# A change to a kernel

A Trainium2 kernel in raw Bass. Each change is traced through the code before it is run; then its result is given, and at the end why.

## The inputs

The reference program's inputs, by name, type and shape:

~~~text
L0_attn_x: float32 [32, 256, 128]
L0_attn_Wq: float32 [128, 128]
L0_attn_bq: float32 [128]
L0_attn_Wk: float32 [128, 128]
L0_attn_bk: float32 [128]
L0_attn_Wv: float32 [128, 128]
L0_attn_bv: float32 [128]
L0_attn_Wo: float32 [128, 128]
L0_attn_bo: float32 [128]
L0_attn_prior_lambda: float32 []
L0_ffn_gate_w: float32 [12, 128]
L0_ffn_expert_bias: float32 [12]
L0_ffn_w1: float32 [8, 256, 128]
L0_ffn_w2: float32 [8, 128, 256]
~~~

## The kernel

This version passes the check below. Parts that the changes do not touch are left out, as marked.

~~~python
from contextlib import ExitStack
import concourse.bass as bass
from concourse import mybir
F32 = mybir.dt.float32
F32R = mybir.dt.float32r
BF16 = mybir.dt.bfloat16
I32 = mybir.dt.int32
ALU = mybir.AluOpType
ACT = mybir.ActivationFunctionType
AX = mybir.AxisListType
P = 128
def wait(eng, sem, value):
    if not (isinstance(value, int) and value <= 0):
        eng.wait_ge(sem, value)
def alone(eng, waits_met):
    eng.sem_inc(waits_met, 1)
def bc(ap, axis, n):
    ap = ap.unsqueeze(axis)
    shape = list(ap.shape)
    shape[axis] = n
    return ap.broadcast_to(shape)
def build(nc, x, wq, bq, wk, bk, wv, bv, wo, bo, lam, gate, ebias, w1, w2, ident, tri, prior, out, reach):
    N, D = x.shape
    E = gate.shape[1]
    FE = w1.shape[1] // 256
    L = prior.shape[0]
    H, HD = 16, 8
    TILES = N // P
    NBATCH = N // L
    G, J = 4, 4
    KT = L // P
    QSCALE = float(HD) ** -0.5
    EPS = 1e-5
    LOWEST = -3.0e38
    SEG = ((0, 8), (8, 8), (16, 16), (32, 16), (48, 16), (0, 16), (16, 16), (32, 16), (48, 8), (56, 8))
    NSEG = len(SEG)
    HALF = 5
    TS = max(n for _, n in SEG)
    GS = 256
    groups = [(2 * n * P + FE * (GS - 1)) // GS for _, n in SEG]
    NG = max(groups)
    SLOTS = NG * GS
    FAR = float(8 * SLOTS)
    MAGIC = float(2 ** 23)
    WE = 1024
    RX, RY = 6, 4
    reach += reach % 2
    WIDE = 32 + 2 * reach
    assert reach <= L // 2 - 32
    def through(counts):
        total = [0]
        for c in counts:
            total.append(total[-1] + c)
        return total
    G0 = through(groups)
    T0 = through(n for _, n in SEG)
    K0 = through(n // 4 for _, n in SEG)
    PHASES = {3: (2, 3), 5: (3, 4), 10: (4, 5), 17: (5, 6), 25: (6, 7), 29: (7, 8)}
    ADDS = {-1: (0, 4, 8), 1: (1, 0, 8), 5: (2, 4, 8), 6: (2, 8, 12), 7: (2, 12, 16),
            29: (6, 0, 4), 30: (6, 4, 12), 31: (6, 12, 16)}
    for first, q in ((10, 3), (17, 4), (23, 5)):
        for i in range(4):
            ADDS[first + i] = (q, 4 * i, 4 * i + 4)
    def landed(q):
        return sum(32 * SEG[i][1] for i in range(q % 2, q + 1, 2))
    assert D == P and FE * 256 == w1.shape[1] and KT == 2 and G * J == H and E == 12 and FE == 8
    sizes = sorted(set(groups))
    xg_all = {(n, i): nc.dram_tensor(f"xg{n}_{i}", (n * GS, 2 * D), BF16).ap() for n in sizes for i in range(2)}
    yg_all = {(n, i): nc.dram_tensor(f"yg{n}_{i}", (n * GS + 16, D), F32).ap() for n in sizes for i in range(2)}
    kq_kept = nc.dram_tensor("kq_kept", (P, 4, L), BF16).ap()
    xg = [xg_all[n, q % 2] for q, n in enumerate(groups)]
    yg = [yg_all[n, q % 2] for q, n in enumerate(groups)]
    with ExitStack() as ctx:
        def sb(name, shape, dt=F32):
            return ctx.enter_context(nc.sbuf_tensor(name, shape, dt))
        def sem(name):
            return ctx.enter_context(nc.semaphore(name))
        x_all = sb("x_all", [P, TILES * D])
        big = sb("big", [P, 2 * TS * D])
        w1_f = big[:, 0:FE * 256].rearrange("p (e f) -> p e f", f=256)
        w2_f = big[:, FE * 256:].rearrange("p (e f) -> p e f", f=2 * D)
        y_back = big[:].rearrange("p (t c d) -> p t c d", c=2, d=D)
        probs = sb("probs", [P, 2, J, 2 * L])
        w_all = sb("w_all", [P, FE * WE], BF16)
        gate_t = sb("gate_t", [P, E])
# ... lines 86 to 181 left out
        banks = ctx.enter_context(nc.psum_tensor("banks", [P, 8, 512], F32))
# ... lines 183 to 191 left out
        R = {n: sem(f"r_{n}") for n in (
# ... lines 193 to 195 left out
        C = {n: sem(f"c_{n}") for n in (
            "up_done hi_ready lo_ready down_done y_ready").split()}
        scattered = [sem(f"scattered{i}") for i in range(2)]
        cols_in = [sem(f"cols_in{i}") for i in range(RX)]
# ... lines 200 to 202 left out
        kq_out = sem("kq_out")
        combined = sem("combined")
        A = {n: sem(f"a_{n}") for n in (
            "stats_done var_ready rstd_ready rstd_step norm_step xn_ready xn_turned xt_hi_ready xt_ready "
            "kq_done kq_hi_ready kq_ready v_done v_ready "
            "raw_done max_done max_step cols_ready cols_turned shift_ready "
            "st_done exp_done pv_done ot_ready ot_turned rden_step o_ready "
            "on_turned o_hi_ready o_ready2 proj_done x_added").split()}
        def tile_cols(t, n=1):
            return x_all[:, bass.ds(t * D, n * D)]
        block = ctx.enter_context(nc.Block())
        @block.sync
        def _(sp):
            x_tiles = x.rearrange("(n p) d -> p n d", p=P)
            xv = x_all[:].rearrange("p (n d) -> p n d", d=D)
            def load_x(q):
                t0, nt = SEG[q]
                sp.dma_start(xv[:, t0:t0 + nt, :], x_tiles[:, t0:t0 + nt, :]).then_inc(x_in[q], 16)
            load_x(0)
            sp.dma_start(ident_f[:], ident).then_inc(consts_in, 16)
# ... lines 223 to 225 left out
            def clear(n, i):
                sp.dma_start(xg_all[n, i].rearrange("(n p) c -> p n c", p=P),
                             bc(zeros[:], 1, 2 * n)).then_inc(zero_in[n, i], 16)
                sp.dma_start(yg_all[n, i][n * GS:n * GS + 16, :], zeros[0:16, :].bitcast(F32)).then_inc(zero_in[n, i], 16)
            load_x(1)
            sp.wait_ge(pool_set, 1)
            clear(sizes[0], 0)
            sp.dma_start(big[:, 0:FE * 256], w1).then_inc(w1_in, 16)
            sp.dma_start(big[:, FE * 256:], w2).then_inc(w2_in, 16)
            clear(sizes[0], 1)
            for n, w in enumerate((wq, wk, wv, wo)):
                sp.dma_start(wstage[:, n, :], w).then_inc(attn_in, 16)
            sp.dma_start(bias_col[:, 0:1], bq.rearrange("o d -> d o")).then_inc(attn_in, 16)
            sp.dma_start(bias_col[:, 1:2], bk.rearrange("o d -> d o")).then_inc(attn_in, 16)
            sp.dma_start(bv_b[:], bv.broadcast_to([P, D])).then_inc(attn_in, 16)
            sp.dma_start(bo_b[:], bo.broadcast_to([P, D])).then_inc(attn_in, 16)
            sp.dma_start(lam_b[:], lam.broadcast_to([P, 1])).then_inc(attn_in, 16)
            for r in range(3):
                sp.dma_start(band[32 * r:32 * r + 32, :],
                             prior[L // 2 - 32:L // 2, L // 2 - 32 - reach:L // 2 + reach]).then_inc(attn_in, 16)
            load_x(2)
            def load_cols(q, g):
                n = G0[q] + g
                if g == 0:
                    sp.wait_ge(scattered[q % 2], landed(q))
                wait(sp, C["up_done"], n + 1 - RX)
                sp.dma_start_transpose(x_cols[:, n % RX], xg[q][g * GS:(g + 1) * GS, :]).then_inc(cols_in[n % RX], 16)
            def store_y(q, g):
                n = G0[q] + g
                if g == 0 and q >= 2:
                    sp.wait_ge(combined, T0[q - 1])
                wait(sp, C["y_ready"], n + 1)
                rows = yg[q][g * GS:(g + 1) * GS, :]
                sp.dma_start(rows.rearrange("(j p) d -> p j d", p=P), y_rows[:, n % RY]).then_inc(y_out[n % RY], 16)
            def store_out(q):
                t0, nt = SEG[q]
                sp.wait_ge(combined, T0[q + 1])
                sp.dma_start(out_tiles[:, t0:t0 + nt, :], xv[:, t0:t0 + nt, :]).then_inc(out_stored, 16)
            out_tiles = out.rearrange("(n p) d -> p n d", p=P)
            AHEAD = RX + 3
            def experts(q, begun=0):
                for g in range(groups[q] + AHEAD):
                    if begun <= g < groups[q]:
                        load_cols(q, g)
                    if g >= AHEAD:
                        store_y(q, g - AHEAD)
            def keep_rows(b):
                sp.wait_ge(A["kq_hi_ready"], b + 1)
                sp.wait_ge(A["kq_ready"], b + 1)
                wait(sp, kq_in[(b - 1) % 2], 96 * ((b - 1) // 2 + 1))
                for part, rows in enumerate((kq_hi, kq_lo)):
                    sp.dma_start(kq_kept[:, 2 * part:2 * part + 2, :], rows[:]).then_inc(kq_out, 16)
            def operand_rows(b):
                sp.wait_ge(kq_out, 32 * (b + 1))
                wait(sp, A["st_done"], 16 * (b - 1))
                for dst, which, parts in ((k_op, 1, (0, 0, 1)), (q_in, 0, (0, 1, 0))):
                    for r in range(3):
                        sp.dma_start(
                            dst[r::4, b % 2, :, :],
                            kq_kept[:, 2 * parts[r] + which, :].rearrange("(g i) c -> i g c", g=G)).then_inc(kq_in[b % 2], 16)
            experts(0)
            experts(1)
            load_x(3)
            clear(sizes[1], 0)
            load_x(4)
            clear(sizes[1], 1)
            keep_rows(0)
            operand_rows(0)
            for b in range(-1, NBATCH - 2):
                if b in PHASES:
                    experts(PHASES[b][0], RX)
                keep_rows(b + 2)
                if b + 1 in PHASES:
                    for g in range(RX):
                        load_cols(PHASES[b + 1][0], g)
                operand_rows(b + 2)
                if b == 27:
                    store_out(5)
            store_out(6)
            experts(8)
            store_out(7)
            experts(9)
            store_out(8)
            store_out(9)
            sp.wait_ge(out_stored, 16 * (NSEG - HALF))
        U, Y, GR, TF = (0, 1), (2, 3), 4, 7
        ST, MX, PV, M = (0, 1, 4), (2, 3), 5, (6, 7)
        RK = 256
        @block.tensor
        def _(pe):
            def turn_tokens(q, k):
                m = K0[q] + k
                wait(pe, R["xn_ready"], m + 1)
                wait(pe, R["xtf_ready"], m)
                for t in range(4):
                    mm = pe.transpose(banks[:, TF, bass.ts(t, P)], xn[:, 4 * k + t, :], ident_f[:])
                mm.then_inc(R["xn_turned"], 1)
            def gate_logits(q, k):
                m = K0[q] + k
                wait(pe, R["xtf_ready"], m + 1)
                if k == 0:
                    wait(pe, R["ranks_read"], q)
                for t in range(4):
                    mm = pe.matmul(banks[:, GR, bass.ts(4 * k + t, E)], xt_f[:, k % 2, bass.ts(t, P)], gate_t[:],
                                   start=True, stop=True)
                mm.then_inc(R["gate_done"], 1)
            def count_ranks(q):
                nt = SEG[q][1]
                wait(pe, R["chosen_ready"], q + 1)
                if q == 0:
                    pe.wait_ge(tri_ready, 1)
                pe.matmul(banks[:, GR, RK:RK + nt * E], tri_h[:], chosen[:, 0:nt * E], start=True, stop=False,
                          skip_group_check=True)
                for k in range(1, nt + 1):
                    mm = pe.matmul(banks[:, GR, RK + k * E:RK + (nt + 1) * E], ones_h[:],
                                   chosen[:, 0:(nt + 1 - k) * E], start=False, stop=k == nt, skip_group_check=True)
                mm.then_inc(R["ranked_done"], 1)
            def route(q):
                nk = SEG[q][1] // 4
                for k in range(nk):
                    turn_tokens(q, k)
                    if k >= 1:
                        gate_logits(q, k - 1)
                gate_logits(q, nk - 1)
                count_ranks(q)
            def load_owners(q, g):
                n = min(8, groups[q] - g)
                return nc.values_load_multi_w_load_instructions(
                    owner[0:1, q % 4, g:g + n], engines=[pe.engine], min_val=0, max_val=(FE - 1) * WE,
                    skip_runtime_bounds_check_because="owner is min(FE - 1) times WE")[1]
            def up(q, g, e):
                n = G0[q] + g
                pe.wait_ge(cols_in[n % RX], 16 * (n // RX + 1))
                wait(pe, C["hi_ready"], n - 1)
                hi, lo = x_cols[:, n % RX, 0, :], x_cols[:, n % RX, 1, :]
                for c in range(2):
                    o = banks[:, U[n % 2], bass.ts(c, GS)]
                    w_hi = w_all[:, bass.ds(e + c * P, P)]
                    w_lo = w_all[:, bass.ds(e + 256 + c * P, P)]
                    pe.matmul(o, w_hi, hi, start=True, stop=False)
                    pe.matmul(o, w_hi, lo, start=False, stop=False)
                    mm = pe.matmul(o, w_lo, hi, start=False, stop=True)
                mm.then_inc(C["up_done"], 1)
            def down(q, g, e):
                n = G0[q] + g
                wait(pe, C["lo_ready"], n + 1)
                wait(pe, C["y_ready"], n - 1)
                for c in range(2):
                    w_hi = w_all[:, bass.ds(e + 512 + c * P, P)]
# ... lines 375 to 382 left out
                mm.then_inc(C["down_done"], 1)
            def experts(q, nxt=None):
                held = {}
                ng = groups[q]
                nk = SEG[nxt][1] // 4 if nxt else 0
                pe.wait_ge(R["owners_ready"], q + 1)
                for g in range(max(ng + 2, 18 if nk else 0)):
                    if g == 0:
                        held.update(zip(range(8), load_owners(q, 0)))
                    if g < ng:
                        up(q, g, held[g])
                    if g % 8 == 7 and g + 1 < ng:
                        held.update(zip(range(g + 1, g + 9), load_owners(q, g + 1)))
                    if 2 <= g < ng + 2:
                        down(q, g - 2, held.pop(g - 2))
                    if 8 <= g < 8 + nk:
                        turn_tokens(nxt, g - 8)
                    if 9 <= g < 9 + nk:
                        gate_logits(nxt, g - 9)
                    if nk and g == 17:
                        count_ranks(nxt)
            def banks_left(b):
                pe.wait_ge(A["exp_done"], 16 * b)
                pe.wait_ge(A["max_done"], 16 * b + 10 if b < NBATCH else 16 * b)
                pe.wait_ge(A["ot_ready"], 2 * b - 1)
                wait(pe, A["shift_ready"], 2 * b + 1 if b < NBATCH else 2 * b)
                wait(pe, A["x_added"], b - 1)
            def banks_back(q, nxt=None):
                pe.wait_ge(C["hi_ready"], G0[q + 1])
                pe.wait_ge(C["y_ready"], G0[q + 1])
                if nxt:
                    pe.wait_ge(R["xtf_ready"], K0[nxt + 1])
                    pe.wait_ge(R["ranks_read"], nxt + 1)
# ... lines 416 to 425 left out
            def turn_tokens_of(b):
                wait(pe, A["xn_ready"], b + 1)
                wait(pe, A["kq_ready"], b)
                wait(pe, A["x_added"], b - 3)
                for t in range(KT):
                    mm = pe.transpose(banks[:, M[0], bass.ts(t, P)], a_xn[:, t, :], ident_f[:])
                mm.then_inc(A["xn_turned"], 1)
            def project(b):
                wait(pe, A["xt_ready"], b + 1)
                for which, w_hi, w_lo in ((0, wq_hi, wq_lo), (1, wk_hi, wk_lo)):
                    o = banks[:, M[0], bass.ts(which, L)]
                    pe.matmul(o, w_hi[:], a_xt_hi[:], start=True, stop=False)
                    pe.matmul(o, w_hi[:], a_xt_lo[:], start=False, stop=False)
                    mm = pe.matmul(o, w_lo[:], a_xt_hi[:], start=False, stop=True)
                mm.then_inc(A["kq_done"], 1)
            def raw_half(par, v, k):
                gp, qt, j = v // 8, v % 8 // 4, v % 4
                r, g = 32 * j, 2 * gp + k
                return pe.matmul(banks[:, MX[v % 2], bass.ts(k, L)],
                                 q_in[r:r + 32, par, g, bass.ts(qt, P)], k_op[r:r + 32, par, g, :],
                                 start=k == 0, stop=True, skip_group_check=True)
            def score_half(b, par, u, k):
                gp, kt, j = u // 8, u % 8 // 4, u % 4
                r, g = 32 * j, 2 * gp + k
                return pe.matmul(banks[:, ST[(16 * b + u) % 3], bass.ts(k, L)], k_op[r:r + 32, par, g, bass.ts(kt, P)],
                                 q_op[r:r + 32, g, :], start=k == 0, stop=True, skip_group_check=True)
# ... lines 452 to 466 left out
            def add_band(bank, tile, r):
                i = 4 * tile + r
                c0, c1 = max(0, 32 * i - reach), min(L, 32 * i + 32 + reach)
                first = c0 - 32 * i + reach
                return pe.matmul(banks[32 * r:32 * r + 32, bank, :].rearrange("p (k c) -> p k c", k=2)[:, :, c0:c1],
                                 thirds[:], bc(band_parts[:, first:first + c1 - c0], 1, 2),
                                 start=False, stop=True, skip_group_check=True)
            def prior_to_scores(b, u0):
                for u in (u0, u0 + 1):
                    for r in range(4):
                        mm = add_band(ST[(16 * b + u) % 3], u % 8 // 4, r)
                    mm.then_inc(A["st_done"], 1)
            def prior_to_raws(v0):
                for v in (v0, v0 + 1):
                    for r in range(4):
                        mm = add_band(MX[v % 2], v % 8 // 4, r)
                    mm.then_inc(A["raw_done"], 1)
# ... lines 484 to 497 left out
            def turn_cols(b, par, gp):
                wait(pe, A["cols_ready"], 2 * b + gp + 1)
                o = banks[:, M[1], :].bitcast(BF16)
                for k in range(2):
                    for qt in range(KT):
                        mm = pe.transpose(o[:, bass.ts(2 * k + qt, P)],
                                          max_cols[:, gp, k, qt].rearrange("p j c -> p (j c)"), ident_h[:])
                mm.then_inc(A["cols_turned"], 1)
            def turn(b, par, ahead=True, main=True, behind=True):
                nxt = 1 - par
                for s in range(8):
# ... lines 509 to 535 left out
                    if s == 3:
                        if main:
                            weighted(b, par, 1)
                            wait(pe, A["v_ready"], min(b + 2, NBATCH))
                            turn_cols(b, par, 1)
                        if b + 2 < NBATCH:
                            project(b + 2)
                    if s == 4:
                        if main:
                            weighted(b, par, 2)
                        if behind:
                            wait(pe, A["ot_ready"], 2 * b)
                            wait(pe, A["o_ready2"], b - 1)
                            wait(pe, A["shift_ready"], 2 * b + 2 if main else 2 * b)
                            for qt in range(KT):
                                if qt == 1:
                                    wait(pe, A["kq_ready"], min(b + 3, NBATCH))
                                    wait(pe, A["x_added"], b - 1)
                                for g in range(G):
# ... lines 555 to 602 left out
        def _(act):
            def token_cols(q, k):
                m = K0[q] + k
                wait(act, R["xn_turned"], m + 1)
                wait(act, R["gate_done"], m - 1)
                act.activation(xt_f[:, k % 2, :], banks[:, TF, :], ACT.Copy).then_inc(R["xtf_ready"], 1)
            def weigh(q):
                wait(act, R["gap_ready"], q + 1)
                wait(act, R["weights_ready"], q)
                nt = SEG[q][1]
                act.activation(tanh_gap[:, 0:nt], gap[:, 0:nt], ACT.Tanh, scale=0.5).then_inc(R["tanh_ready"], 1)
            def route(q):
                for k in range(SEG[q][1] // 4):
                    token_cols(q, k)
                weigh(q)
            def silu(q, g):
                n = G0[q] + g
                wait(act, C["up_done"], n + 1)
                wait(act, C["lo_ready"], n - 2)
                act.activation(h_f[:, n % 3, :], banks[:, U[n % 2], :], ACT.Silu)
                wait(act, C["down_done"], n - 3)
                act.activation(h_hi[:, n % 4, :], banks[:, U[n % 2], :], ACT.Silu).then_inc(C["hi_ready"], 1)
            def take_y(q, g):
                n = G0[q] + g
                wait(act, C["down_done"], n + 1)
                wait(act, y_out[n % RY], 16 * (n // RY))
                act.activation(y_rows[:, n % RY].rearrange("p j d -> p (j d)"), banks[:, Y[n % 2], 0:GS],
                               ACT.Copy).then_inc(C["y_ready"], 1)
            def experts(q, nxt=None):
                ng = groups[q]
                nk = SEG[nxt][1] // 4 if nxt else 0
                for g in range(max(ng + 2, 17 if nk else 0)):
                    if g < ng:
                        silu(q, g)
                    if 2 <= g < ng + 2:
                        take_y(q, g - 2)
                    if 8 <= g < 8 + nk:
                        token_cols(nxt, g - 8)
                    if nk and g == 16:
                        weigh(nxt)
# ... lines 643 to 647 left out
            def token_cols_of(b):
                wait(act, A["xn_turned"], b + 1)
                wait(act, A["v_done"], b)
                act.activation(a_xt_hi[:], banks[:, M[0], 0:L], ACT.Copy).then_inc(A["xt_hi_ready"], 1)
            def high_part(b):
                wait(act, A["kq_done"], b + 1)
                wait(act, kq_out, 32 * b)
                for which in range(2):
                    i = act.activation(kq_hi[:, which, :], banks[:, M[0], bass.ts(which, L)], ACT.Identity,
                                       bias=bias_col[:, which:which + 1])
                i.then_inc(A["kq_hi_ready"], 1)
            def turn(b, par, ahead=True, main=True, behind=True):
                for s in range(8):
                    if s == 2 and behind:
# ... lines 662 to 670 left out
                    for u in (2 * s, 2 * s + 1):
                        if main:
                            q = u // 4
                            wait(act, A["st_done"], 16 * b + u + 1)
                            wait(act, A["pv_done"], 8 * b + 2 * q - 2)
                            act.activation(probs[:, q % 2, u % 4, :], banks[:, ST[(16 * b + u) % 3], :],
# ... lines 677 to 699 left out
        def _(pool):
# ... lines 701 to 708 left out
            pool.iota(rank[:], pattern=[[-1, E]], base=E, channel_multiplier=0,
                      allow_small_or_imprecise_dtypes=True).then_inc(pool_set, 1)
            pool.memset(neg_half[:], -0.5)
            pool.memset(q_in[:], 0.0).then_inc(pool_set, 1)
            def token_root(q):
                pool.wait_ge(R["aggr_done"], q + 1)
                nt = SEG[q][1]
                pool.tensor_scalar(var_eps[:, 0:nt], meanvar[:, 0:nt, 1], EPS, 1.0, ALU.add,
                                   ALU.mult).then_inc(R["eps_added"], 1)
                pool.wait_ge(R["eps_added"], q + 1)
                pool.tensor_tensor(rstd[:, 0:nt], var_eps[:, 0:nt], neg_half[:, 0:nt],
                                   ALU.pow).then_inc(R["rstd_done"], 1)
            def pace(paced, c):
                if paced:
                    pool.wait_ge(paced[0], paced[1 + c])
            def scatter_rows(q, t0, t1, paced=None):
                if t0 == 0:
                    pool.wait_ge(R["split_done"], K0[q + 1])
                    pool.wait_ge(R["slots_ready"], q + 1)
                    pool.wait_ge(zero_in[groups[q], q % 2], 32)
                    if q >= 2:
                        pool.wait_ge(C["up_done"], G0[q - 1])
                for t in range(t0, t1):
                    for c in range(2):
                        pace(paced, c)
                        pool.indirect_dma_start(
                            xg[q], bass.IndirectOffsetOnAxis(slots[:, q % 4, c, t:t + 1], 0),
                            xs[:, q % 2, t, :], None, bounds_check=groups[q] * GS - 1,
                            oob_is_err=False).then_inc(scattered[q % 2], 16)
            def gather_rows(q, t0, t1, paced=None):
                if t0 == 0:
                    for r in range(RY):
                        pool.wait_ge(y_out[r], 16 * ((G0[q + 1] - r + RY - 1) // RY))
                wait(pool, combined, T0[q] + t1 - TS)
                for t in range(t0, t1):
                    for c in range(2):
                        pace(paced, c)
                        i = (T0[q] + t) % TS
                        pool.indirect_dma_start(
                            y_back[:, i, c, :], None, yg[q],
                            bass.IndirectOffsetOnAxis(slots[:, q % 4, c, t:t + 1], 0)).then_inc(gathered[i], 16)
            def attention_constants():
                n = [0]
                def done(ins):
                    n[0] += 1
                    ins.then_inc(pool_split, 1)
                    pool.wait_ge(pool_split, n[0])
                def split(hi, lo, src):
                    done(pool.tensor_copy(hi, src))
                    return pool.tensor_tensor(lo, src, hi, ALU.subtract)
                pool.memset(max_cols[:], 0.0)
                done(pool.memset(v_op[:], 0.0))
                pool.memset(v_op[:, :, :, :, HD:HD + 1], 1.0)
                pool.wait_ge(attn_in, 192)
                pool.wait_ge(dve_set, 3)
                split(wq_hi[:], wq_lo[:], wq_s[:])
                split(wk_hi[:], wk_lo[:], wstage[:, 1, :])
                split(wv_hi[:], wv_lo[:], wstage[:, 2, :])
                split(wo_hi[:], wo_lo[:], wstage[:, 3, :]).then_inc(attn_pool_ready, 1)
            def root(S, b, n, ve, rs, mv):
                wait(pool, S["var_ready"], b + 1)
                alone(pool, waits_met)
                pool.tensor_scalar(ve[:], mv[:, :, 1], EPS, 1.0, ALU.add, ALU.mult).then_inc(S["rstd_step"], 1)
                wait(pool, S["rstd_step"], b + 1)
                wait(pool, S["xn_ready"], b)
                pool.tensor_tensor(rs[:], ve[:], neg_half[:, 0:n], ALU.pow).then_inc(S["rstd_ready"], 1)
            def norm_apply(S, b, tile0, n, mv, rs, dst):
                wait(pool, S["var_ready"], b + 1)
                wait(pool, S["xn_turned"], b)
                pool.tensor_tensor(dst[:], tile_cols(tile0, n).rearrange("p (t d) -> p t d", d=D),
                                   bc(mv[:, :, 0], 2, D), ALU.subtract).then_inc(S["norm_step"], 1)
                wait(pool, S["norm_step"], b + 1)
                wait(pool, S["rstd_ready"], b + 1)
                pool.tensor_tensor(dst[:], dst[:], bc(rs[:], 2, D), ALU.mult).then_inc(S["xn_ready"], 1)
            def batch_norm(b):
                root(A, b, KT, a_var_eps, a_rstd, a_meanvar)
                norm_apply(A, b, KT * b, KT, a_meanvar, a_rstd, a_xn)
            def two_a_step(rows, q, t0, t1, b, step=0):
                for t in range(t0, t1):
                    turn, at = b + (step + t - t0) // 8, (step + t - t0) % 8
                    count = 16 * turn + 2 * at
                    rows(q, t, t + 1, (A["st_done"], count + 1, count + 2))
                    if at == 5 and turn + 3 < NBATCH:
                        batch_norm(turn + 3)
            def one_a_step(rows, q, t0, t1, b):
                for t in range(t0, t1):
                    turn, at = b + (t - t0) // 4, 2 * ((t - t0) % 4)
                    count = 16 * turn + 2 * at
                    rows(q, t, t + 1, (A["st_done"], count + 2, count + 4))
                    if at == 4 and turn + 3 < NBATCH:
                        batch_norm(turn + 3)
            def beside_block(q, t0, t1, block):
                for i, t in enumerate(range(t0, t1)):
                    groups_done = [G0[block] + min(2 * i + c + 1, groups[block]) for c in range(2)]
                    gather_rows(q, t, t + 1, (C["y_ready"], *groups_done))
                    if i == 1:
                        token_root(block + 1)
            def norm_turns(b0, b1):
                for b in range(b0, b1):
                    batch_norm(b + 3)
            token_root(0)
            scatter_rows(0, 0, 2)
            token_root(1)
            scatter_rows(0, 2, 8)
            scatter_rows(1, 0, 8)
            attention_constants()
            beside_block(0, 0, 8, 1)
            norm_turns(-3, 0)
            two_a_step(gather_rows, 1, 0, 8, 0)
            two_a_step(scatter_rows, 2, 0, 16, 1)
            token_root(3)
            two_a_step(scatter_rows, 3, 0, 16, 3)
            beside_block(2, 0, 12, 3)
            one_a_step(gather_rows, 2, 12, 16, 5)
            one_a_step(scatter_rows, 4, 0, 16, 6)
            beside_block(3, 0, 12, 4)
            one_a_step(gather_rows, 3, 12, 16, 10)
            one_a_step(scatter_rows, 5, 0, 16, 11)
            norm_turns(15, 17)
            beside_block(4, 0, 12, 5)
            one_a_step(gather_rows, 4, 12, 16, 17)
            one_a_step(scatter_rows, 6, 0, 16, 18)
            one_a_step(gather_rows, 5, 0, 12, 22)
            beside_block(5, 12, 16, 6)
            one_a_step(scatter_rows, 7, 0, 16, 25)
            beside_block(6, 0, 12, 7)
            two_a_step(scatter_rows, 8, 0, 8, 29)
            two_a_step(gather_rows, 6, 12, 16, 30)
            two_a_step(gather_rows, 7, 0, 12, 30, 4)
            token_root(9)
            scatter_rows(9, 0, 8)
            gather_rows(7, 12, 16)
            gather_rows(8, 0, 8)
            gather_rows(9, 0, 8)
        @block.vector
        def _(dve):
            def norm_stats(S, b, tile0, n, st, mv):
                q = next(i for i in range(HALF) if SEG[i][0] + SEG[i][1] > tile0)
                dve.wait_ge(combined, T0[q] + tile0 + n - SEG[q][0])
                wait(dve, S["stats_done"], b)
                for t in range(n):
                    i = dve.bn_stats(st[:, t, :], tile_cols(tile0 + t))
                i.then_inc(S["stats_done"], 1)
                wait(dve, S["stats_done"], b + 1)
                wait(dve, S["xn_ready"], b)
                alone(dve, waits_met)
                for t in range(n):
                    i = dve.bn_aggr(mv[:, t, :], st[:, t, :])
                i.then_inc(S["var_ready"], 1)
            steps = [0]
            def link(ins):
                steps[0] += 1
                ins.then_inc(R["step"], 1)
                dve.wait_ge(R["step"], steps[0])
            def token_stats(q, k):
                t0 = SEG[q][0]
                if k == 0 and q < HALF:
                    dve.wait_ge(x_in[q], 16)
                if k == 0 and q >= HALF:
                    dve.wait_ge(A["x_added"], (t0 + SEG[q][1]) // KT)
                for t in range(4 * k, 4 * k + 4):
                    i = dve.bn_stats(stats[:, t, :], tile_cols(t0 + t))
                i.then_inc(R["stats_done"], 1)
            def token_moments(q):
                dve.wait_ge(R["stats_done"], K0[q + 1])
                wait(dve, R["xn_ready"], K0[q])
                for t in range(SEG[q][1]):
                    i = dve.bn_aggr(meanvar[:, t, :], stats[:, t, :])
                i.then_inc(R["aggr_done"], 1)
# ... lines 878 to 893 left out
            def first_choice(q):
                nt = SEG[q][1]
                dve.wait_ge(R["gate_done"], K0[q + 1])
                link(dve.tensor_tensor(logits[:, 0:nt], banks[:, GR, 0:nt * E].rearrange("p (t e) -> p t e", e=E),
                                       bc(ebias_b[:], 1, nt), ALU.add))
                link(dve.tensor_reduce(top0[:, 0:nt], logits[:, 0:nt], AX.X, ALU.max))
                link(dve.tensor_tensor(eq[:, 0:nt], logits[:, 0:nt], bc(top0[:, 0:nt], 2, E), ALU.is_equal))
                link(dve.tensor_tensor(ranked[:, 0:nt], eq[:, 0:nt], bc(rank[:], 1, nt), ALU.mult))
                link(dve.tensor_reduce(first0[:, 0:nt], ranked[:, 0:nt], AX.X, ALU.max))
                link(dve.tensor_tensor(hot0[:, 0:nt], bc(rank[:], 1, nt), bc(first0[:, 0:nt], 2, E), ALU.is_equal))
# ... lines 904 to 916 left out
            def weights(q):
                nt = SEG[q][1]
                dve.wait_ge(R["tanh_ready"], q + 1)
                dve.tensor_scalar(wts[:, q % 4, 0, 0:nt], tanh_gap[:, 0:nt], 0.25, 0.25, ALU.mult, ALU.add)
                dve.tensor_scalar(wts[:, q % 4, 1, 0:nt], tanh_gap[:, 0:nt], -0.25, 0.25, ALU.mult,
                                  ALU.add).then_inc(R["weights_ready"], 1)
                dve.wait_ge(R["weights_ready"], q + 1)
                dve.scalar_tensor_tensor(z0[:, 0:nt], first0[:, 0:nt], float(E - FE), wts[:, q % 4, 0, 0:nt], ALU.is_le, ALU.mult)
                link(dve.scalar_tensor_tensor(z1[:, 0:nt], first1[:, 0:nt], float(E - FE), wts[:, q % 4, 1, 0:nt],
                                              ALU.is_le, ALU.mult))
                link(dve.tensor_tensor(w_zero[:, 0:nt], z0[:, 0:nt], z1[:, 0:nt], ALU.add))
# ... lines 928 to 940 left out
            def token_slots(q):
# ... lines 942 to 953 left out
                dve.tensor_scalar(slots[:, q % 4, 1, 0:nt], slot1[:, 0:nt], float(groups[q] * GS), None,
                                  ALU.min).then_inc(R["slots_ready"], 1)
            def add_zero_experts(q, k):
                for t in range(4 * k, 4 * k + 4):
                    xt = tile_cols(SEG[q][0] + t)
                    i = dve.scalar_tensor_tensor(xt, xn[:, t, :], w_zero[:, t:t + 1], xt, ALU.mult, ALU.add)
                i.then_inc(R["zero_added"], 1)
            def route(q):
                nk = SEG[q][1] // 4
                for k in range(nk):
                    token_stats(q, k)
                token_moments(q)
                for k in range(nk):
                    token_norm(q, k)
                first_choice(q)
                second_choice(q)
                weights(q)
                expert_bases(q)
                token_slots(q)
                for k in range(nk):
                    add_zero_experts(q, k)
            def combine(q, t):
                n = T0[q] + t
                dve.wait_ge(gathered[n % TS], 32 * (n // TS + 1))
                dve.wait_ge(R["zero_added"], K0[q + 1])
                xt = tile_cols(SEG[q][0] + t)
                link(dve.scalar_tensor_tensor(xt, y_back[:, n % TS, 0, :], wts[:, q % 4, 0, t:t + 1], xt,
                                              ALU.mult, ALU.add))
                dve.scalar_tensor_tensor(xt, y_back[:, n % TS, 1, :], wts[:, q % 4, 1, t:t + 1], xt,
                                         ALU.mult, ALU.add).then_inc(combined, 1)
            def low_part(q, g):
                n = G0[q] + g
                dve.wait_ge(C["hi_ready"], n + 1)
                wait(dve, C["down_done"], n - 3)
                dve.tensor_tensor(h_lo[:, n % 4, :], h_f[:, n % 3, :], h_hi[:, n % 4, :],
                                  ALU.subtract).then_inc(C["lo_ready"], 1)
            def experts(q, nxt=None):
                ng = groups[q]
                nk = SEG[nxt][1] // 4 if nxt else 0
                for g in range(max(ng, 19 + nk if nk else 0)):
                    if g < ng:
                        low_part(q, g)
                    if g < nk:
                        token_stats(nxt, g)
                    if nk and g == 4:
                        token_moments(nxt)
                    if 6 <= g < 6 + nk:
                        token_norm(nxt, g - 6)
                    if nk and g == 13:
                        first_choice(nxt)
                    if nk and g == 14:
                        second_choice(nxt)
                    if nk and g == 16:
                        weights(nxt)
                    if nk and g == 17:
                        expert_bases(nxt)
                    if nk and g == 18:
                        token_slots(nxt)
                    if 19 <= g < 19 + nk:
                        add_zero_experts(nxt, g - 19)
                    if q == 8 and g < 12:
                        combine(7, g)
                if q == 3:
                    for t in range(4):
                        combine(2, t)
                if q == 8:
                    for t in range(12, 16):
                        combine(7, t)
            n = [0]
            def done(ins):
                n[0] += 1
                ins.then_inc(dve_set, 1)
                dve.wait_ge(dve_set, n[0])
            wv4 = w_all[:].rearrange("p (e c) -> p e c", c=WE)
            def first_weights():
                dve.wait_ge(w1_in, 16)
                done(dve.tensor_copy(wv4[:, :, 0:256], w1_f))
                dve.tensor_tensor(wv4[:, :, 256:512], w1_f, wv4[:, :, 0:256],
                                  ALU.subtract).then_inc(ffn_ready, 1)
            def second_weights():
                dve.wait_ge(w2_in, 16)
                done(dve.tensor_copy(wv4[:, :, 512:768], w2_f))
                dve.tensor_tensor(wv4[:, :, 768:1024], w2_f, wv4[:, :, 512:768],
                                  ALU.subtract).then_inc(ffn_ready, 1)
                dve.wait_ge(attn_in, 192)
                dve.tensor_scalar(wq_s[:], wstage[:, 0, :], QSCALE, None, ALU.mult).then_inc(dve_set, 1)
                n[0] += 1
            def attention_constants():
                dve.tensor_scalar(bias_col[:, 0:1], bias_col[:, 0:1], QSCALE, None, ALU.mult)
                iv = ident_f[:].rearrange("p (j c) -> p j c", c=32)
                done(dve.tensor_reduce(k_rows[:, 0:1], iv[:, :, 3:8:4], AX.XY, ALU.add))
                dve.tensor_copy(k_op[:].rearrange("p b g c -> p (b g c)"),
                                k_rows[:, 0:1].broadcast_to([P, 2 * G * L]))
                done(dve.tensor_reduce(thirds_f[:], ident_f[0:96, :].rearrange("p (j c) -> p c j", c=32), AX.X, ALU.add))
                dve.tensor_copy(thirds[:], thirds_f[:])
                dve.memset(three_rows[:], 0.0)
                done(dve.tensor_copy(bo_parts[:], bo_b[:]))
                for r in range(0, 96, 32):
                    dve.memset(three_rows[r:r + 1, :], 1.0)
                done(dve.tensor_tensor(bo_b[:], bo_b[:], bo_parts[:], ALU.subtract))
                dve.tensor_copy(bo_parts[32:33, :], bo_b[32:33, :])
                done(dve.tensor_copy(bo_parts[64:65, :], bo_b[64:65, :]))
                dve.tensor_tensor(bo_parts[64:65, :], bo_b[64:65, :], bo_parts[64:65, :], ALU.subtract)
                done(dve.tensor_scalar(band[:], band[:], lam_b[0:96, 0:1], None, ALU.mult))
                done(dve.tensor_copy(band_parts[:], band[:]))
                done(dve.tensor_tensor(band[:], band[:], band_parts[:], ALU.subtract))
                dve.tensor_copy(band_parts[32:64, :], band[32:64, :])
                done(dve.tensor_copy(band_parts[64:96, :], band[64:96, :]))
                dve.tensor_tensor(band_parts[64:96, :], band[64:96, :], band_parts[64:96, :],
                                  ALU.subtract).then_inc(attn_ready, 1)
# ... lines 1064 to 1071 left out
            second_weights()
            experts(0)
            attention_constants()
            experts(1, 2)
            MX, M = (2, 3), (6, 7)
            def batch_stats(b):
                norm_stats(A, b, KT * b, KT, a_stats, a_meanvar)
            def maxima(b, v):
                gp, qt, j = v // 8, v % 8 // 4, v % 4
                wait(dve, A["raw_done"], 16 * b + v + 1)
                if v % 8 == 0:
                    wait(dve, A["cols_ready"], 2 * b + gp - 1)
                dve.tensor_reduce(row_max[:, gp, :, qt, j], banks[:, MX[v % 2], :].rearrange("p (k c) -> p k c", k=2),
                                  AX.X, ALU.max).then_inc(A["max_done"], 1)
            def columns(b, gp):
                wait(dve, A["max_done"], 16 * b + 8 * gp + 8)
                wait(dve, A["cols_turned"], 2 * b + gp - 1)
                rm = row_max[:, gp].rearrange("p k t j -> p (k t) j")
                mc = max_cols[:, gp].rearrange("p k t j c -> p (k t) j c")
                hi, lo = mc[:, :, :, 3], mc[:, :, :, 7]
                dve.tensor_scalar(hi, rm, -1.0, None, ALU.mult).then_inc(A["max_step"], 1)
                wait(dve, A["max_step"], 2 * b + gp + 1)
                dve.scalar_tensor_tensor(lo, rm, -1.0, hi, ALU.mult, ALU.subtract).then_inc(A["cols_ready"], 1)
            def merge(b, par, gp):
                wait(dve, A["cols_turned"], 2 * b + gp + 1)
                dve.wait_ge(kq_in[par], 96 * (b // 2 + 1))
                wait(dve, A["st_done"], 16 * b - 8 + 8 * gp)
                two = slice(2 * gp, 2 * gp + 2)
                dve.tensor_tensor(q_op[:, two, :].rearrange("p g c -> p (g c)"),
                                  banks[:, M[1], :].bitcast(BF16)[:, 0:2 * L],
                                  q_in[:, par, two, :].rearrange("p g c -> p (g c)"), ALU.add).then_inc(A["shift_ready"], 1)
            def token_low(b):
                wait(dve, A["xt_hi_ready"], b + 1)
                dve.tensor_tensor(a_xt_lo[:], banks[:, M[0], 0:L], a_xt_hi[:], ALU.subtract).then_inc(A["xt_ready"], 1)
            def low_part_of(b):
                wait(dve, A["kq_hi_ready"], b + 1)
                for which in range(2):
                    i = dve.scalar_tensor_tensor(kq_lo[:, which, :], banks[:, M[0], bass.ts(which, L)],
                                                 bias_col[:, which:which + 1], kq_hi[:, which, :], ALU.add, ALU.subtract)
                i.then_inc(A["kq_ready"], 1)
            def turn(b, par, ahead=True, main=True, behind=True):
                nxt = 1 - par
                q, t0, t1 = ADDS.get(b, (0, 0, 0))
                for s in range(8):
# ... lines 1116 to 1129 left out
                    if s == 2 and main:
                        columns(b, 1)
                    if s == 2 and b + 2 < NBATCH:
                        token_low(b + 2)
                    if s == 3 and b + 2 < NBATCH:
                        low_part_of(b + 2)
                    if s == 1 and ahead:
# ... lines 1137 to 1141 left out
                    if s == 4 and behind:
# ... lines 1143 to 1147 left out
                        dve.tensor_tensor(o_n[:].rearrange("p q (h d) -> p q h d", d=HD), ov[:, :, :, 0:HD],
                                          bc(rden[:], 3, HD), ALU.mult).then_inc(A["o_ready"], 1)
                    if s == 5 and b + 3 < NBATCH:
                        batch_stats(b + 3)
                    if s == 6 and ahead:
                        columns(b + 1, 0)
                    if s == 7 and behind:
# ... lines 1155 to 1157 left out
                        dve.tensor_tensor(xt, banks[:, M[0], 0:KT * D], xt,
                                          ALU.add).then_inc(A["x_added"], 1)
                    for t in range(t0, t1):
                        if s == (4 if main else 2) + (t - t0) // (2 if t1 - t0 > 4 else 1):
                            combine(q, t)
            combine(0, 0)
            combine(0, 1)
            batch_stats(0)
            combine(0, 2)
            combine(0, 3)
            batch_stats(1)
            token_low(0)
            low_part_of(0)
            turn(-1, 1, main=False, behind=False)
            turn(0, 0, behind=False)
            for b in range(1, NBATCH - 1):
                if b in PHASES:
                    experts(*PHASES[b])
                turn(b, b % 2)
            turn(NBATCH - 1, 1, ahead=False)
            turn(NBATCH, 0, ahead=False, main=False)
            route(9)
            experts(8)
            experts(9)
            for t in range(SEG[8][1]):
                combine(8, t)
            for t in range(SEG[9][1]):
                combine(9, t)
def kernel(**inputs):
    import numpy as np
    import concourse.bacc as bacc
    from concourse.bass_utils import run_bass_kernel_spmd
    def f32(name):
        return np.asarray(inputs[name])
    x = f32("L0_attn_x")
    B, L, D = x.shape
    w1, w2 = f32("L0_ffn_w1"), f32("L0_ffn_w2")
    FE, F, _ = w1.shape
    pos = np.arange(L, dtype=np.float32)
    dist = np.abs(pos[:, None] - pos[None, :])
    prior = np.zeros_like(dist)
    for period, weight, sigma in ((1.0, 0.8, 0.5), (30.0, 0.4, 2.0)):
        prior = prior + np.float32(weight) * np.exp(-(dist - np.float32(period)) ** 2 / np.float32(2.0 * sigma ** 2))
    arrays = {
        "x": x.reshape(B * L, D),
        "wq": f32("L0_attn_Wq").T, "bq": f32("L0_attn_bq").reshape(1, D),
        "wk": f32("L0_attn_Wk").T, "bk": f32("L0_attn_bk").reshape(1, D),
        "wv": f32("L0_attn_Wv").T, "bv": f32("L0_attn_bv").reshape(1, D),
        "wo": f32("L0_attn_Wo").T, "bo": f32("L0_attn_bo").reshape(1, D),
# ... lines 1207 to 1217 left out
    args = [nc.dram_tensor(f"in_{k}", v.shape, mybir.dt.from_np(v.dtype), kind="ExternalInput").ap()
            for k, v in arrays.items()]
    out = nc.dram_tensor("out", (B * L, D), F32, kind="ExternalOutput").ap()
    reach = int(dist[prior != 0].max())
    build(nc, *args, out, reach)
    r = run_bass_kernel_spmd(nc, [{f"in_{k}": v for k, v in arrays.items()}], core_ids=[0])
    return r.results[0]["out"].reshape(B, L, D)
~~~

## The check

Each version is built for the chip and then run in the instruction-level simulator with its race detector on. The run must end, and the outputs must be finite and agree with the reference within bounds. A version can fail by a data race, a semaphore race, a deadlock, NaN or inf, wrong values, a read of memory that it has not written, or a refusal by the build. The simulator fills memory that was never written with NaN and refuses most reads of bytes that still belong to an earlier tile.

## Change 1, to the kernel above

~~~diff
--- before.py
+++ after.py
@@ -55,10 +55,10 @@
     G0 = through(groups)
     T0 = through(n for _, n in SEG)
     K0 = through(n // 4 for _, n in SEG)
-    PHASES = {3: (2, 3), 5: (3, 4), 10: (4, 5), 17: (5, 6), 25: (6, 7), 29: (7, 8)}
-    ADDS = {-1: (0, 4, 8), 1: (1, 0, 8), 5: (2, 4, 8), 6: (2, 8, 12), 7: (2, 12, 16),
-            29: (6, 0, 4), 30: (6, 4, 12), 31: (6, 12, 16)}
-    for first, q in ((10, 3), (17, 4), (23, 5)):
+    PHASES = {4: (2, 3), 7: (3, 4), 11: (4, 5), 17: (5, 6), 25: (6, 7), 29: (7, 8)}
+    ADDS = {-1: (0, 4, 8), 0: (1, 0, 2), 1: (1, 2, 6), 2: (1, 6, 8), 4: (2, 0, 4), 7: (2, 8, 12), 8: (2, 12, 16),
+            29: (6, 0, 8), 30: (6, 8, 16)}
+    for first, q in ((11, 3), (17, 4), (23, 5)):
         for i in range(4):
             ADDS[first + i] = (q, 4 * i, 4 * i + 4)
     def landed(q):
@@ -253,7 +253,8 @@
             def store_y(q, g):
                 n = G0[q] + g
                 if g == 0 and q >= 2:
-                    sp.wait_ge(combined, T0[q - 1])
+                    used = max((i for i in range(q) if groups[i] == groups[q] and i % 2 == q % 2), default=-1)
+                    wait(sp, combined, T0[used + 1])
                 wait(sp, C["y_ready"], n + 1)
                 rows = yg[q][g * GS:(g + 1) * GS, :]
                 sp.dma_start(rows.rearrange("(j p) d -> p j d", p=P), y_rows[:, n % RY]).then_inc(y_out[n % RY], 16)
@@ -303,8 +304,8 @@
                     store_out(5)
             store_out(6)
             experts(8)
+            experts(9)
             store_out(7)
-            experts(9)
             store_out(8)
             store_out(9)
             sp.wait_ge(out_stored, 16 * (NSEG - HALF))
@@ -783,26 +784,29 @@
             def batch_norm(b):
                 root(A, b, KT, a_var_eps, a_rstd, a_meanvar)
                 norm_apply(A, b, KT * b, KT, a_meanvar, a_rstd, a_xn)
-            def two_a_step(rows, q, t0, t1, b, step=0):
+            def spread(rows, q, t0, t1, b, steps, first=0):
+                n = 2 * (t1 - t0)
+                normed = b + (first > 5)
                 for t in range(t0, t1):
-                    turn, at = b + (step + t - t0) // 8, (step + t - t0) % 8
-                    count = 16 * turn + 2 * at
-                    rows(q, t, t + 1, (A["st_done"], count + 1, count + 2))
-                    if at == 5 and turn + 3 < NBATCH:
-                        batch_norm(turn + 3)
-            def one_a_step(rows, q, t0, t1, b):
-                for t in range(t0, t1):
-                    turn, at = b + (t - t0) // 4, 2 * ((t - t0) % 4)
-                    count = 16 * turn + 2 * at
-                    rows(q, t, t + 1, (A["st_done"], count + 2, count + 4))
-                    if at == 4 and turn + 3 < NBATCH:
-                        batch_norm(turn + 3)
-            def beside_block(q, t0, t1, block):
+                    at = [first + (2 * (t - t0) + c) * steps // n for c in range(2)]
+                    if normed * 8 + 6 <= b * 8 + at[0] and normed + 3 < NBATCH:
+                        batch_norm(normed + 3)
+                        normed += 1
+                    same = at[0] == at[1]
+                    counts = [16 * b + 2 * at[0] + (1 if same else 2), 16 * b + 2 * at[1] + 2]
+                    rows(q, t, t + 1, (A["st_done"], *counts))
+                if normed * 8 + 6 <= b * 8 + first + steps and normed + 3 < NBATCH:
+                    batch_norm(normed + 3)
+            def beside_block(rows, q, t0, t1, block, done="y_ready", root=True):
+                n = 2 * (t1 - t0)
+                ng = groups[block]
+                rooted = not root
                 for i, t in enumerate(range(t0, t1)):
-                    groups_done = [G0[block] + min(2 * i + c + 1, groups[block]) for c in range(2)]
-                    gather_rows(q, t, t + 1, (C["y_ready"], *groups_done))
-                    if i == 1:
+                    after = [1 + (2 * i + c) * ng // n for c in range(2)]
+                    if not rooted and after[1] > 3:
                         token_root(block + 1)
+                        rooted = True
+                    rows(q, t, t + 1, (C[done], G0[block] + after[0], G0[block] + after[1]))
             def norm_turns(b0, b1):
                 for b in range(b0, b1):
                     batch_norm(b + 3)
@@ -812,33 +816,32 @@
             scatter_rows(0, 2, 8)
             scatter_rows(1, 0, 8)
             attention_constants()
-            beside_block(0, 0, 8, 1)
+            beside_block(gather_rows, 0, 0, 8, 1)
             norm_turns(-3, 0)
-            two_a_step(gather_rows, 1, 0, 8, 0)
-            two_a_step(scatter_rows, 2, 0, 16, 1)
+            spread(gather_rows, 1, 0, 8, 0, 16)
+            spread(scatter_rows, 2, 0, 16, 2, 16)
             token_root(3)
-            two_a_step(scatter_rows, 3, 0, 16, 3)
-            beside_block(2, 0, 12, 3)
-            one_a_step(gather_rows, 2, 12, 16, 5)
-            one_a_step(scatter_rows, 4, 0, 16, 6)
-            beside_block(3, 0, 12, 4)
-            one_a_step(gather_rows, 3, 12, 16, 10)
-            one_a_step(scatter_rows, 5, 0, 16, 11)
-            norm_turns(15, 17)
-            beside_block(4, 0, 12, 5)
-            one_a_step(gather_rows, 4, 12, 16, 17)
-            one_a_step(scatter_rows, 6, 0, 16, 18)
-            one_a_step(gather_rows, 5, 0, 12, 22)
-            beside_block(5, 12, 16, 6)
-            one_a_step(scatter_rows, 7, 0, 16, 25)
-            beside_block(6, 0, 12, 7)
-            two_a_step(scatter_rows, 8, 0, 8, 29)
-            two_a_step(gather_rows, 6, 12, 16, 30)
-            two_a_step(gather_rows, 7, 0, 12, 30, 4)
+            spread(gather_rows, 2, 0, 4, 4, 4)
+            spread(scatter_rows, 3, 0, 16, 4, 20, 4)
+            beside_block(gather_rows, 2, 4, 16, 3)
+            spread(scatter_rows, 4, 0, 16, 7, 32)
+            beside_block(gather_rows, 3, 0, 12, 4)
+            spread(gather_rows, 3, 12, 16, 11, 8)
+            spread(scatter_rows, 5, 0, 16, 12, 32)
+            norm_turns(16, 17)
+            beside_block(gather_rows, 4, 0, 12, 5)
+            spread(gather_rows, 4, 12, 16, 17, 8)
+            spread(scatter_rows, 6, 0, 16, 18, 32)
+            spread(gather_rows, 5, 0, 12, 22, 24)
+            beside_block(gather_rows, 5, 12, 16, 6)
+            spread(scatter_rows, 7, 0, 16, 25, 32)
+            beside_block(gather_rows, 6, 0, 16, 7)
+            spread(scatter_rows, 8, 0, 8, 29, 8)
+            spread(gather_rows, 7, 0, 12, 30, 16)
             token_root(9)
-            scatter_rows(9, 0, 8)
-            gather_rows(7, 12, 16)
-            gather_rows(8, 0, 8)
+            beside_block(scatter_rows, 9, 0, 8, 8, "hi_ready", False)
+            beside_block(gather_rows, 7, 12, 16, 9, "hi_ready", False)
+            beside_block(gather_rows, 8, 0, 8, 9, "hi_ready", False)
             gather_rows(9, 0, 8)
         @block.vector
         def _(dve):
@@ -1014,11 +1017,8 @@
                     if q == 8 and g < 12:
                         combine(7, g)
                 if q == 3:
-                    for t in range(4):
+                    for t in range(4, 8):
                         combine(2, t)
-                if q == 8:
-                    for t in range(12, 16):
-                        combine(7, t)
             n = [0]
             def done(ins):
                 n[0] += 1
@@ -1179,6 +1179,8 @@
             route(9)
             experts(8)
             experts(9)
+            for t in range(12, 16):
+                combine(7, t)
             for t in range(SEG[8][1]):
                 combine(8, t)
             for t in range(SEG[9][1]):
~~~

### Trace

1. Hunks in order.
 - `PHASES`/`ADDS`: expert blocks 2, 3, 4 move to turns 4, 7, 11, and the combines of segments 1, 2, 3, 6 move. Touches `combined`, `y_back`, `x_all`.
 - `store_y`: the `combined` wait now follows the last user of the same `yg`.
 - SP tail: `experts(9)` goes before `store_out(7)`.
 - Pool: `spread` replaces the two step helpers, and `beside_block` takes `rows`, `done`, `root`.
 - Pool schedule rewritten. Touches `scattered`, `gathered`, `rstd`, `a_xn`.
 - DVE `experts`: q 3 combines tiles 4..7 of segment 2, and the q 8 tail is gone.
 - DVE tail: `combine(7, 12..15)` comes after `experts(9)`.

2. Numbers. 8 tiles give (2048+2040)//256 = 15 groups, 16 tiles give 23. G0 = 0,15,30,53,76,99,122,145,168,183,198. T0 = 0,8,16,32,48,64,80,96,112,120,128. NBATCH is 32.

3. Does DVE wait on a `combined` value that only it can raise later? Combine order is q0 0..3; turn -1 q0 4..7; turn 0 q1 0,1; turn 1 2..5; turn 2 6,7; turn 4 q2 0..3; after experts(3) 4..7; turns 7, 8 the rest; 11..14 q3; 17..20 q4; 23..26 q5; 29, 30 q6; then q7, q8, q9. Every tile appears once and in order, so the count names a tile. `batch_stats(b + 3)` at s 5 needs 2b+8. Turn 0: 8, held 9. Turn 1: 10, held 11. Turn 2: 12, held at least 14. Turn 4: 16, held at least 16. Turn 6: 20, held 20 exactly. Turn 7: 22, held at least 24. Turn 10: 28, held 32. Turn 11: 30. Turn 12: 32, held 36 or more. Turn 28: 64, held 80. No self-wait.

4. Does the s formula reach all tiles? Two tiles use s 4,5; four use 4..7; eight divide by 2 and use 4..7. All are within `range(8)`.

5. `store_y`: may `yg` be overwritten before its gather ends? Buffers are (15,0): q0,q8; (15,1): q1,q9; (23,0): q2,q4,q6; (23,1): q3,q5,q7. The waits are q2,q3: none, first writers; q4: 32; q5: 48; q6: 64; q7: 80; q8: 8; q9: 16. Each is T0 after the previous user. `combine` waits `gathered[n % TS]` at its full count before raising `combined`, so the reads have landed. The Trainium skill makes only the full count of 16 per DMA a completion signal, and the gathers use 32 for two. Are they reachable? Phase 11 needs 32, reached in turn 8; phase 17 needs 48, turn 14; phase 25 needs 64, turn 20; phase 29 needs 80, turn 26. Yes. `clear` writes only the 16 rows after `n * GS`, disjoint from the stores.

6. Is each `batch_norm` issued once, and before a later turn needs it? `norm_turns(-3, 0)` gives 0,1,2.
 - `spread(gather,1,0,8,0,16)`: pairs (0,1)..(14,15), norms 3 and 4 before (6,7) and (14,15).
 - `spread(scatter,2,..,2,16)`: (0,0)..(15,15), norms 5, 6.
 - `spread(gather,2,0,4,4,4)`: (0,0)..(3,3), none, and its final test 38 <= 36 fails.
 - `spread(scatter,3,..,4,20,4)`: at = 4+20i//32: (4,4),(5,5),(6,7) gives 7; t 7 is (12,13), t 8 (14,14) gives 8; t 14 (21,22), t 15 (22,23) gives 9. The t 14 pair waits step 6 of turn 6 only, so turn 7 is not awaited first.
 - `spread(scatter,4,..,7,32)`: 10..13; turn 11: 14; turns 12..15: 15..18; `norm_turns(16,17)`: 19; turn 17: 20; 18..21: 21..24; 22..24: 25..27; 25..28: 28..31.
 Exactly 3..31.

7. Could Pool wait for stats while DVE waits for a gather issued after that norm? Turn 0: DVE combines (1,0) at s 4 before the stats at s 5, and that gather is paced at counts 2, 4, ahead of norm 3. `combine(1,1)` is paced at 6, 8, also ahead. Turn 1: at s 4 tile 2, issued in turn 0. Turn 4: tile (2,0) at count 65,66, before scatter 3. Most later combines use gathers of earlier turns or phases, and the gathers of the others are issued ahead of any norm whose stats DVE has yet to give. No cycle.

8. Does the scatter block its own phase? For block 2, SP in iteration 3 runs `load_cols(2,..)`, waiting `landed(2)`, before `operand_rows(5)`. The last scatter waits `st_done` 32+30+2 = 64, the end of turn 3, and `operand_rows(5)` waits 64 itself; operand 4, for turn 3's look-ahead, went out in iteration 2. Block 3: 64+46+2 = 112, end of turn 6. Block 4: 112+62+2 = 176, end of turn 10. Block 5: 256, turn 15. All fit.

9. `xg` and `scattered` reuse: `pool.wait_ge(C["up_done"], G0[q - 1])` is kept, so segment q-2 has been read before its buffer or semaphore moves again. Scatter 9 needs 168, reached in block 7. `xs` reuse sits in `token_norm`, partly left out; its lines are not touched.

10. `token_root`: 0,1 direct, 2 beside block 1, 3 direct, 4..8 beside blocks 3..7, 9 direct. DVE would stall at g 6 without rstd, having given `low_part` 0..6, enough for `y_ready` +3. Block 1: after = (1,1),(2,3), root before (4,5). Block 3: (1,1),(2,3), root before (4,5). Block 6: (1,3), root before (6,9). Block 7: root before i 2. Each earlier wait is at most +3, so the root is reached. Upper ends: block 1 15, block 3 23, block 6 21, block 7 23; none exceeds the groups. The parameter `root` shadows the function only inside `beside_block`, which calls `token_root`.

11. `y_back` slots: the gather waits `combined` at T0+t+1-16. Gather 2 up to t 15 needs 16, held. Gather 3 t 11 needs 28, held 32. Gather 5 t 11 needs 60, held 64. Gather 6 t 15 needs 80, held since turn 26. Gather 7 t 8 needs 89, given in turn 30 s 4, paced in turn 31; Pool owes no norm there. The three `q % 4` parts of `slots` and `wts` are rewritten four segments later, after the old one is combined.

12. x side for routing: segment 5 at phase 11 needs `x_added` 8, held 10. Segment 6 needs 16 at 17, held 16. Segment 7 24 at 25, segment 8 28 at 29: held.

13. Tail. `store_out(6)` needs 96, reached in turn 30. DVE `route(9)` gives slots before `experts(8)`; Pool scatters 9 on `hi_ready` up to 183, which block 8 alone supplies. SP `experts(8)` needs no scatter of 9; `experts(9)` then sees `landed(9)`. Gathers 7 12..15 wait `hi_ready` 183+14 and `combined` at most 96. Gathers 8 need `combined` at most 104, and block 8 brought it to 108. Gather 9 needs 112, from `combine(7, 12..15)` after `experts(9)`, whose gathers precede it on Pool. The old SP order would wait 112 before `experts(9)`; the swap removes that cycle.

14. `y_out` at gather 8 while block 9 stores: could a later store satisfy it? `take_y` waits `16 * (n // RY)` before reusing a row, so a slot has one store in flight. This closes.

15. Operands are unchanged in shape and engine, with no new memory. PE and ACT outer loops are left out; the printed loops are driven by `PHASES`. Riskiest access: the stores of blocks 8 and 9 into `yg`, on the shortened wait, closed by `wait(sp, combined, T0[used + 1])`. The forecast is a pass; the remaining doubt is in the unseen loops.

Verdict before the run: it passes the check (chance of passing: 86 in 100).

### Result

The version passed the check. It also gave the right result on a Trainium2 chip.

## Why change 1 passed

A near version deadlocked:

~~~text
DeadlockException: Deadlock detected!
simulate(): machine quiescent with 5 timeline(s) still parked — deadlock:
  Core 0: ACT waits for PE, PE waits for DVE, DVE waits for PL, PL waits for ACT.
  Core 0: ACT is stuck at I-29423 (EventSemaphore, just before kernel.py:609): r_xn_turned (Sem128) is 24 and must be >= 25. PE I-19489 (Matmult, kernel.py:322) would add 1, but comes 4 instructions after I-19485, where PE is stuck; 7 more instructions would add to it.
[cut]
~~~

From that version to this one:

~~~diff
--- before.py
+++ after.py
@@ -801,9 +801,11 @@
                 n = 2 * (t1 - t0)
                 ng = groups[block]
+                rooted = not root
                 for i, t in enumerate(range(t0, t1)):
-                    after = [G0[block] + min(1 + (2 * i + c) * max(ng, n) // n, ng) for c in range(2)]
-                    rows(q, t, t + 1, (C[done], *after))
-                    if i == 1 and root:
+                    after = [1 + (2 * i + c) * ng // n for c in range(2)]
+                    if not rooted and after[1] > 3:
                         token_root(block + 1)
+                        rooted = True
+                    rows(q, t, t + 1, (C[done], G0[block] + after[0], G0[block] + after[1]))
             def norm_turns(b0, b1):
                 for b in range(b0, b1):
~~~

The easiest place to break is `token_root(block + 1)` inside `beside_block`. `gather_rows` of segment 5, tiles 12..15, beside block 6 has n = 8 and ng = 23, so its pairs are (1,3), (6,9), and so on. In the near version the root came after the pair of `i == 1`, so Pool first needed `y_ready` at G0[6]+9 = 131.

ACT's `experts` runs `take_y(q, 6)` at g 8, which raises `y_ready` to 129. It then enters `token_cols(nxt, 0)` and waits `xn_turned` at K0[7]+1 = 25. PE's transposes wait `xn_ready`. DVE is likely in `token_norm` of segment 7, short of the root (body left out). Pool waits on ACT.

The message shows this ring: "r_xn_turned (Sem128) is 24 and must be >= 25", PE for DVE, DVE for PL, PL for ACT. Pool's exact wait is not printed, so 131 is the likely one.

Now `if not rooted and after[1] > 3:` issues the root before the pair (6,9), after a wait of at most +3, which ACT gives before g 8. In every rooted call the pairs ahead of the root stay at +3 or less. The rule comes from the code's in-order waits. The run and the chip agree with it.

The trace in hindsight. Step 10 decided it: "Block 6: (1,3), root before (6,9)" recounts exactly, and it is the spot where the near version hung. Step 13 also closes a real cycle, that of `store_out(7)` waiting for 112 before `experts(9)`.

Two side statements are false. Step 4, "four use 4..7": turn -1 has `main=False` and its four tiles use steps 2..5, still within the range. Step 11, "The three `q % 4` parts": there are four.

Step 15 names the `yg` stores as riskiest; step 5 closes them, but the root's place had the thinner margin. Step 9 on `xs` and step 10 on DVE's stall lean on `token_norm`, whose definition is left out entirely, not partly as step 9 says. The doubt about the unseen PE and ACT outer loops is settled for this version by the passing run.

To carry over. When paced waits are spread by a ratio over a block and the same queue also issues something that block's pipeline needs, compute the largest count waited for ahead of it in the shortest call (here four tiles over 23 groups). Compare that with what the other engines can raise before they stall on it.
